# Storing half-turn diagonal pairs once in the cross-attention convolution, with four transpose buffers and banks for its query tiles

A Trainium2 kernel in raw Bass, reviewed for correctness before it was run.

## The reference

~~~python
import numpy as np
import jax
import jax.numpy as jnp
def _softmax(x, axis=-1):
    return jax.nn.softmax(x, axis=axis)
def _gelu(x):
    return jax.nn.gelu(x, approximate=True)
def _silu(x):
    return jax.nn.silu(x)
def _sigmoid(x):
    return jax.nn.sigmoid(x)
def _layernorm(x, axis=-1, eps=1e-05):
    m = jnp.mean(x, axis=axis, keepdims=True)
    v = jnp.var(x, axis=axis, keepdims=True)
    return (x - m) / jnp.sqrt(v + eps)
def _scatter_add(tgt, idx, src, axis=0):
    return tgt.at[idx].add(src)
def _segment_sum(src, seg, n):
    return jax.ops.segment_sum(src, seg, n)
kernel_name = 'mk_decoder_preln_d1_seqx_r4_133749'
def setup_inputs(seed: int=0):
    np.random.seed(seed)
    _w = jnp.asarray
    def _rec_inputs():
        import jax
        import jax.numpy as jnp
        _rk = jax.random.key(seed)
        x = 0.0003765 + 1 * jax.random.normal(jax.random.fold_in(_rk, 1), (8, 256, 512), jnp.float32)
        _lenS = 256 - jax.random.randint(jax.random.fold_in(_rk, 7), (8,), 0, max(1, 256 // 4) + 1, jnp.int32)
        _lenS2 = 256 - jax.random.randint(jax.random.fold_in(_rk, 8), (8,), 0, max(1, 256 // 4) + 1, jnp.int32)
        _ctx_2048P = jax.random.normal(jax.random.fold_in(_rk, 11), (8, 16, 512), jnp.float32)
        _ctx_2048c = jax.random.dirichlet(jax.random.fold_in(_rk, 511), 0.3 * jnp.ones((16,), jnp.float32), (8, 256))
        _ctx_2048t = jnp.einsum('bsk,bkd->bsd', _ctx_2048c, _ctx_2048P)
        _ctx_2048t = _ctx_2048t * jax.lax.rsqrt(jnp.mean(jnp.square(_ctx_2048t)) + 1e-12) * 0.953939
        ctx_2048 = -0.000292821 + 1.00034 * (_ctx_2048t + 0.3 * jax.random.normal(jax.random.fold_in(_rk, 611), (8, 256, 512), jnp.float32))
        return (x, ctx_2048)
    x, ctx_2048 = _rec_inputs()
    def _L0_attn_setup():
        import jax, jax.numpy as jnp
        import numpy as np
        import math
        N_HEADS = 32
        N_GROUPS = 8
        D_HEAD = 64
        D_MODEL = 512
        def _rope(x):
            S, D = (x.shape[-2], x.shape[-1])
            inv_freq = 1.0 / 10000.0 ** (jnp.arange(0, D, 2, dtype=jnp.float32) / D)
            freqs = jnp.arange(S, dtype=jnp.float32)[:, None] * inv_freq[None, :]
            cos = jnp.repeat(jnp.cos(freqs), 2, axis=-1)
            sin = jnp.repeat(jnp.sin(freqs), 2, axis=-1)
            x2 = x.reshape(*x.shape[:-1], D // 2, 2)
            rot = jnp.stack([-x2[..., 1], x2[..., 0]], axis=-1).reshape(x.shape)
            return x * cos + rot * sin
        key = jax.random.key(seed)
        ks = jax.random.split(key, 6)
        hidden_states = jax.random.normal(ks[0], (2, 512, D_MODEL), dtype=jnp.float32)
        s = 0.02
        Wq = jax.random.normal(ks[1], (D_MODEL, N_HEADS * D_HEAD), dtype=jnp.float32) * s
        Wk = jax.random.normal(ks[2], (D_MODEL, N_GROUPS * D_HEAD), dtype=jnp.float32) * s
        Wv = jax.random.normal(ks[3], (D_MODEL, N_GROUPS * D_HEAD), dtype=jnp.float32) * s
        Wo = jax.random.normal(ks[4], (N_HEADS * D_HEAD, D_MODEL), dtype=jnp.float32) * s
        bo = jnp.zeros((D_MODEL,), dtype=jnp.float32)
        return {'hidden_states': hidden_states, 'Wq': Wq, 'Wk': Wk, 'Wv': Wv, 'Wo': Wo, 'bo': bo}
    _L0_attn_all = _L0_attn_setup()
    _L0_attn_in = {k: v for k, v in _L0_attn_all.items() if k in ('Wq', 'Wk', 'Wv', 'Wo', 'bo')}
    del _L0_attn_all
    def _L0_xattn_setup():
        import jax, jax.numpy as jnp
        import numpy as np
        key = jax.random.key(seed)
        k1, k2, k3, k4, k5 = jax.random.split(key, 5)
        B, D_MODEL, L = (2, 256, 512)
        HEAD_DIM = 8
        H = D_MODEL // HEAD_DIM
        return {'k': jax.random.normal(k1, (B, D_MODEL, L), dtype=jnp.float32), 'v': jax.random.normal(k2, (B, D_MODEL, L), dtype=jnp.float32), 'q': jax.random.normal(k3, (B, D_MODEL, L), dtype=jnp.float32), 'ssm_kernel': jax.random.normal(k4, (H, L), dtype=jnp.float32), 'D': jax.random.normal(k5, (H,), dtype=jnp.float32), 'head_dim': HEAD_DIM}
    _L0_xattn_all = _L0_xattn_setup()
    _L0_xattn_in = {k: v for k, v in _L0_xattn_all.items() if k in ('ssm_kernel', 'D')}
    del _L0_xattn_all
    def _L0_ffn_setup():
        import jax, jax.numpy as jnp
        import numpy as np
        GROUP_SIZE = 64
        def ternary_quant(w_fp32, g=GROUP_SIZE):
            w = w_fp32.astype(jnp.bfloat16)
            w_g = w.reshape(-1, g)
            scale = jnp.clip(jnp.mean(jnp.abs(w_g), axis=-1, keepdims=True), 1e-08, None)
            q = jnp.clip(jnp.round(w_g / scale), -1, 1)
            w_hat = (q * scale).reshape(w.shape)
            return w + jax.lax.stop_gradient(w_hat - w)
        def rms_norm(x):
            eps = jnp.finfo(x.dtype).eps.astype(jnp.float32)
            xf = x.astype(jnp.float32)
            inv = jax.lax.rsqrt(jnp.mean(xf * xf, axis=-1, keepdims=True) + eps)
            return (xf * inv).astype(x.dtype)
        key = jax.random.key(seed)
        k1, k2, k3 = jax.random.split(key, 3)
        B, S, D = (2, 512, 512)
        H = 4 * D
        x = jax.random.normal(k1, (B, S, D), dtype=jnp.float32).astype(jnp.bfloat16)
        w_gate_up = jax.random.normal(k2, (2 * H, D), dtype=jnp.float32) * 0.02
        w_proj = jax.random.normal(k3, (D, H), dtype=jnp.float32) * 0.02
        return {'x': x, 'w_gate_up': w_gate_up, 'w_proj': w_proj}
    _L0_ffn_all = _L0_ffn_setup()
    _L0_ffn_in = {k: v for k, v in _L0_ffn_all.items() if k in ('w_gate_up', 'w_proj')}
    del _L0_ffn_all
    return {'x': x, 'ctx_2048': ctx_2048, 'L0_attn_Wq': _L0_attn_in['Wq'], 'L0_attn_Wk': _L0_attn_in['Wk'], 'L0_attn_Wv': _L0_attn_in['Wv'], 'L0_attn_Wo': _L0_attn_in['Wo'], 'L0_attn_bo': _L0_attn_in['bo'], 'L0_xattn_ssm_kernel': _L0_xattn_in['ssm_kernel'], 'L0_xattn_D': _L0_xattn_in['D'], 'L0_ffn_w_gate_up': _L0_ffn_in['w_gate_up'], 'L0_ffn_w_proj': _L0_ffn_in['w_proj']}
def reference(x, ctx_2048, L0_attn_Wq, L0_attn_Wk, L0_attn_Wv, L0_attn_Wo, L0_attn_bo, L0_xattn_ssm_kernel, L0_xattn_D, L0_ffn_w_gate_up, L0_ffn_w_proj):
    import jax
    import jax.numpy as jnp
    def _L0_attn_ref(hidden_states, Wq, Wk, Wv, Wo, bo):
        import jax, jax.numpy as jnp
        import numpy as np
        import math
        N_HEADS = 32
        N_GROUPS = 8
        D_HEAD = 64
        D_MODEL = 512
        def _rope(x):
            S, D = (x.shape[-2], x.shape[-1])
            inv_freq = 1.0 / 10000.0 ** (jnp.arange(0, D, 2, dtype=jnp.float32) / D)
            freqs = jnp.arange(S, dtype=jnp.float32)[:, None] * inv_freq[None, :]
            cos = jnp.repeat(jnp.cos(freqs), 2, axis=-1)
            sin = jnp.repeat(jnp.sin(freqs), 2, axis=-1)
            x2 = x.reshape(*x.shape[:-1], D // 2, 2)
            rot = jnp.stack([-x2[..., 1], x2[..., 0]], axis=-1).reshape(x.shape)
            return x * cos + rot * sin
        N, S, _ = hidden_states.shape
        n_rep = N_HEADS // N_GROUPS
        q = (hidden_states @ Wq).reshape(N, S, N_HEADS, D_HEAD).transpose(0, 2, 1, 3)
        k = (hidden_states @ Wk).reshape(N, S, N_GROUPS, D_HEAD).transpose(0, 2, 1, 3)
        v = (hidden_states @ Wv).reshape(N, S, N_GROUPS, D_HEAD).transpose(0, 2, 1, 3)
        q = _rope(q)
        k = _rope(k)
        k = jnp.repeat(k, n_rep, axis=1)
        v = jnp.repeat(v, n_rep, axis=1)
        scores = jnp.einsum('bhsd,bhtd->bhst', q, k)
        slopes = 2.0 ** (-(jnp.arange(1, N_HEADS + 1, dtype=jnp.float32) * 8.0 / N_HEADS))
        pos = jnp.arange(S, dtype=jnp.float32)
        alibi = -jnp.abs(pos[:, None] - pos[None, :])[None] * slopes[:, None, None]
        scores = (scores + alibi[None]) / math.sqrt(D_HEAD)
        scores = 30.0 * jnp.tanh(scores / 30.0)
        causal = jnp.tril(jnp.ones((S, S), dtype=bool))
        scores = jnp.where(causal[None, None], scores, -jnp.inf)
        probs = jax.nn.softmax(scores, axis=-1)
        ctx = jnp.einsum('bhst,bhtd->bhsd', probs, v)
        ctx = ctx.transpose(0, 2, 1, 3).reshape(N, S, N_HEADS * D_HEAD)
        return ctx @ Wo + bo
    def _L0_xattn_ref(k, v, q, ssm_kernel, D, head_dim):
        import jax, jax.numpy as jnp
        import numpy as np
        B, HD, L = k.shape
        H = HD // head_dim
        fft_size = 2 * L
        k_ = k.reshape(B, H, head_dim, L)
        v_ = v.reshape(B, H, head_dim, L)
        q_ = q.reshape(B, H, head_dim, L)
        kv = jnp.einsum('bhil,bhjl->bijhl', k_, v_)
        kv_f = jnp.fft.rfft(kv, n=fft_size)
        kernel_f = jnp.fft.rfft(ssm_kernel, n=fft_size)
        y = jnp.fft.irfft(kv_f * kernel_f, n=fft_size)[..., :L]
        out = y + kv * D[None, None, None, :, None]
        out = jnp.einsum('bijhl,bhil->bjhl', out, q_)
        out = jnp.transpose(out, (0, 2, 1, 3)).reshape(B, H * head_dim, L)
        return out.astype(k.dtype)
    def _L0_ffn_ref(x, w_gate_up, w_proj):
        import jax, jax.numpy as jnp
        import numpy as np
        GROUP_SIZE = 64
        def ternary_quant(w_fp32, g=GROUP_SIZE):
            w = w_fp32.astype(jnp.bfloat16)
            w_g = w.reshape(-1, g)
            scale = jnp.clip(jnp.mean(jnp.abs(w_g), axis=-1, keepdims=True), 1e-08, None)
            q = jnp.clip(jnp.round(w_g / scale), -1, 1)
            w_hat = (q * scale).reshape(w.shape)
            return w + jax.lax.stop_gradient(w_hat - w)
        def rms_norm(x):
            eps = jnp.finfo(x.dtype).eps.astype(jnp.float32)
            xf = x.astype(jnp.float32)
            inv = jax.lax.rsqrt(jnp.mean(xf * xf, axis=-1, keepdims=True) + eps)
            return (xf * inv).astype(x.dtype)
        wq_gu = ternary_quant(w_gate_up)
        gu = jnp.einsum('bsd,hd->bsh', x, wq_gu)
        gate, up = jnp.split(gu, 2, axis=-1)
        h = jax.nn.silu(gate) * up
        hn = rms_norm(h)
        wq_p = ternary_quant(w_proj)
        return jnp.einsum('bsh,dh->bsd', hn, wq_p)
    x = x + _L0_attn_ref(_layernorm(x, axis=-1), L0_attn_Wq, L0_attn_Wk, L0_attn_Wv, L0_attn_Wo, L0_attn_bo)
    x = x + _L0_xattn_ref(ctx_2048, ctx_2048, _layernorm(x, axis=-1), L0_xattn_ssm_kernel, L0_xattn_D, 8)
    x = x + _L0_ffn_ref(_layernorm(x, axis=-1), L0_ffn_w_gate_up, L0_ffn_w_proj)
    return x
_drawn_inputs = setup_inputs
def setup_inputs(seed=0):
    import zlib
    import numpy as np
    out = dict(_drawn_inputs(seed))
    spreads = {'L0_attn_bo': (0.0, 0.1)}
    factors = {'L0_attn_Wq': 4.55, 'L0_attn_Wk': 4.544, 'L0_ffn_w_gate_up': 5.229, 'L0_ffn_w_proj': 5.222}
    for name, (base, spread) in spreads.items():
        noise = np.random.default_rng([zlib.crc32(name.encode()), seed]).standard_normal(out[name].shape)
        drawn = base * np.exp(spread * noise) if base else spread * noise
        out[name] = jnp.asarray(drawn.astype(out[name].dtype))
    for name, factor in factors.items():
        out[name] = (out[name] * factor).astype(out[name].dtype)
    return out
~~~

## The kernel before

This version passed the check below.

Parts that the change does not touch are left out, as marked.

~~~python
from contextlib import ExitStack
import concourse.bass as bass
import numpy as np
from concourse import mybir
F32 = mybir.dt.float32
F16 = mybir.dt.float16
BF16 = mybir.dt.bfloat16
I32 = mybir.dt.int32
ALU = mybir.AluOpType
ACT = mybir.ActivationFunctionType
AX_X = mybir.AxisListType.X
AX_XY = mybir.AxisListType.XY
ABSMAX = bass.bass_isa.ReduceOp.absmax
P = 128
B, S, D = 8, 256, 512
TT = S // P
DB = D // P
NH, NG, DH = 32, 8, 64
REP = NH // NG
QT, KT = NH // 2, NG // 2
KV = NG * DH
CB = NH * DH // P
CAUSAL = S + P
HM, HD = 32, 8
ND = HD // 2 + 1
WRAP = HD + ND - 1
LB = D // P
HID = 4 * D
HB = HID // P
GROUP = 64
AHEAD = 4
WQT = (2 * HID * D + D * HID) // (P * 512) // B
GUT = 2 * HID // P // B
LN_EPS = 1e-5
RMS_EPS = float(np.finfo(np.float32).eps)
ACT_SCALE = 2.0 ** 8
W_TOP = 2.0 ** 13
QK_DOWN = 2.0 ** -16
V_DOWN = 2.0 ** -17
SQ = 32
Q_PIECES, O_PIECES = 4, 8
RING = 3
CAP = 30.0
SLOPES = [float(np.float32(2.0) ** np.float32(-(h + 1) * 8.0 / NH)) for h in range(NH)]
def decoder_layer(nc, x, ctx_pairs, wq, wk, wv, wo, bo, kern, dcoef, w_gu, w_p, rope_cos, rope_sin, dist, ident, out):
    x2_d = nc.dram_tensor("x2_scratch", (B * S, D), F32).ap()
    kpad_d = nc.dram_tensor("kernel_padded", (HM, P + D), F32).ap()
    guq_d = nc.dram_tensor("gate_up_ternary", (2 * HID, D), BF16).ap()
    pq_d = nc.dram_tensor("proj_ternary", (D, HID), BF16).ap()
# ... lines 50 to 56 left out
    with ExitStack() as stack:
        def sem(name):
            return stack.enter_context(nc.semaphore(name))
        def sb_in(where):
            return lambda name, shape, dt=F32: where.enter_context(nc.sbuf_tensor(name, shape, dt))
        sb = sb_in(stack)
        bank = stack.enter_context(nc.psum_tensor("bank", [P, 8, 512], F32))
        ident_s = sb("ident_s", [P, P])
        ln_stats = sb("ln_stats", [P, TT, 6])
        ln_mv = sb("ln_mv", [P, TT, 2])
# ... lines 67 to 69 left out
        with ExitStack() as p1:
# ... lines 71 to 88 left out
            dist_s = sb1("dist_s", [P, CAUSAL])
            bo_s = sb1("bo_s", [P, D])
            rsum = sb1("rsum", [P, 2 * S])
            rsumT = sb1("rsumT", [P, 2 * S])
            rinv = sb1("rinv", [P, 2 * S // SQ])
            ctx32 = sb1("ctx32", [P, 2, 2, S])
            wmax = sb1("wmax", [P, 4])
            wmax_piece = sb1("wmax_piece", [P, Q_PIECES + O_PIECES])
            wtop = sb1("wtop", [P, 4])
            wpow = sb1("wpow", [P, 4])
            winv = sb1("winv", [P, 4])
            wscale = sb1("wscale", [P, 4])
            cap_scale = sb1("cap_scale", [P, 1])
            dist_scale = sb1("dist_scale", [P, 1])
            undo_o = sb1("undo_o", [P, 1])
            dcol = sb1("dcol", [HM, 1])
            gsum = sb1("gsum", [P, WQT, 512 // GROUP])
            gscale = sb1("gscale", [P, WQT, 512 // GROUP], BF16)
            gthr = sb1("gthr", [P, WQT, 512 // GROUP])
            w_bf = sb1("w_bf", [P, WQT, 512], BF16)
            wffn = sb1("wffn", [P, WQT, 512])
        with ExitStack() as p2:
            sb2 = sb_in(p2)
            x2r = sb2("x2r", [P, B * TT, D])
            hbuf = sb2("hbuf", [P, TT, D])
            ln2_stats = sb2("ln2_stats", [P, B * TT, 6])
            ln2_mv = sb2("ln2_mv", [P, B * TT, 2])
            ln2_var = sb2("ln2_var", [P, B * TT])
            ln2_rstd = sb2("ln2_rstd", [P, B * TT])
            kv = sb2("kv", [P, 2, LB * B, ND * HD])
            cpair = sb2("cpair", [P, AHEAD, LB * B, WRAP])
            toep = sb2("toep", [P, AHEAD, D])
            outT = sb2("outT", [P, LB, B, HM, HD])
            with ExitStack() as p2a:
                sb2a = sb_in(p2a)
                qT = sb2a("qT", [P, LB, B, HM, WRAP])
                prod = sb2a("prod", [P, LB * B, HD, HD])
                guT = sb2a("guT", [P, DB, 2 * HID], BF16)
                pT = sb2a("pT", [P, HB, D], BF16)
                sqsum = sb2a("sqsum", [P, 2, 2 * S])
                sumT = sb2a("sumT", [P, S])
                mean = sb2a("mean", [P, S // SQ])
                rms = sb2a("rms", [P, S // SQ])
                rmsT = sb2a("rmsT", [P, S])
                ones = sb2a("ones", [P, P])
            with ExitStack() as p3:
                sb3 = sb_in(p3)
                stage = sb3("stage", [P, LB, S])
                h3_hi = sb3("h3_hi", [P, 2, DB, S], F16)
                h3_lo = sb3("h3_lo", [P, 2, DB, S], F16)
                silu = sb3("silu", [P, 2, 2 * S])
                hid = sb3("hid", [P, 2, HB, S])
                hn_hi = sb3("hn_hi", [P, HB, S], F16)
                square = toep[:, 0:2, :]
                hn_lo = kv[:].rearrange("p a c n -> p (a c n)").bitcast(F16)[:, 0:HB * S].rearrange("p (c s) -> p c s", c=HB)
        wq_raw = region_o[:].rearrange("p (k n) -> p k n", k=DB)
        wo_parts = region_o[:].bitcast(F16).rearrange("p (v c n) -> p v c n", v=2, c=CB)
# ... lines 146 to 148 left out
        sc = region_c[:].rearrange("p (n h c) -> p n h c", n=3, h=REP)
        kpad = w_bf[0:HM].rearrange("p t n -> p (t n)").bitcast(F32)[:, 0:P + D]
        wffn_parts = wffn[:].rearrange("p t n -> p (t n)").bitcast(BF16).rearrange("p (v t n) -> p v t n", v=2, t=WQT)
        wo_raw = wffn[:, 0:4].rearrange("p (v c) n -> p v c n", v=2)
        w_by, w_ternary = wffn_parts[:, 0], wffn_parts[:, 1]
        I_K, I_V, I_Q, I_O = range(4)
        q_cols = [slice(c * (NH * DH // Q_PIECES), (c + 1) * (NH * DH // Q_PIECES)) for c in range(Q_PIECES)]
        o_rows = [slice(c * (CB // O_PIECES), (c + 1) * (CB // O_PIECES)) for c in range(O_PIECES)]
        k_cols, v_cols = slice(NH * DH, NH * DH + KV), slice(NH * DH + KV, NH * DH + 2 * KV)
        W_PIECES = {
            I_K: [(wk_raw, w_hi[:, :, k_cols], w_lo[:, :, k_cols])],
# ... lines 160 to 163 left out
        FIRST = {I_K: 0, I_V: 1, I_Q: 2, I_O: 2 + Q_PIECES}
# ... lines 165 to 262 left out
        N_ROPE, N_CONST = 2, 2
        QUANT_STORES = 16 * (1 + WQT - GUT)
        STEPS = NG + 2
        PREP_AT, TURN_AT = 0, 1
        WO_SCALED = O_PIECES // 2
        OUT_AT, TURN3_AT = 1, 4
        PLACED_K, PLACED_Q = 16 * 8, 16 * 4
        QUANT_STEPS = 11
        THRESHOLDS, DIGITS = 4, 8
        TURN = 512
        GU_TURNS = 2 * HID // TURN
        TURNS = GU_TURNS + HID // TURN
        K_BANK = 4
# ... lines 276 to 283 left out
        def _(sp):
# ... lines 285 to 297 left out
            def store_x2(b):
                sp.wait_ge(x2_ready, TT * (b + 1))
                sp.dma_start(x2_t[b], xres[:]).then_inc(x2_stored, 16)
            def load_piece(n, dst, src):
                sp.dma_start(dst, src).then_inc(w_in[n], 16)
            sp.dma_start(ident_s[:], ident).then_inc(ident_in, 16)
            load_x(0)
            load_piece(FIRST[I_K], wk_raw, wk.rearrange("(k p) n -> p k n", p=P))
# ... lines 306 to 319 left out
            load_x(1)
            def place(dst, src, v, done):
                for rows in (0, P // 2):
                    to, at = rows + (1 - v) * DH // 2, rows + v * DH // 2
                    sp.dma_start(dst[to:to + DH // 2], src[at:at + DH // 2]).then_inc(done, 16)
            def place_parts(b):
                sp.wait_ge(k_lo_done, 2 * (b + 1))
# ... lines 327 to 352 left out
            def load_head(h, p):
                src = bass.AP(kpad_d.tensor, h * (P + D) + 1, [[1, P], [1, D]])
                sp.dma_start(toep[:, p, :], src).then_inc(toep_in[p], 16)
                sp.dma_start(cpair[:, p], ctx_pairs[h]).then_inc(toep_in[p], 16)
            def turn_over(b):
# ... lines 358 to 370 left out
            def load_x2(tiles):
                rows = x2_d[tiles.start * P:tiles.stop * P]
                sp.dma_start(x2r[:, tiles, :], rows.rearrange("(n p) d -> p n d", p=P)).then_inc(x2r_in, 16)
            sp.wait_ge(v_filled, TT * B)
            load_x2(slice(0, (B - 2) * TT))
# ... lines 376 to 387 left out
            with sp.Fori(0, B) as b:
                sp.wait_ge(y_done, TT * (b + 1))
                sp.dma_start(out_t[b], x2r[:, bass.ds(TT * b, TT), :]).then_inc(out_stored, 16)
            sp.wait_ge(out_stored, 16 * B)
        @block.tensor
        def _(pe):
            def split_product(dst, pairs, first, last):
                n = len(pairs)
                for k, ((lh, ll), (rh, rl)) in enumerate(pairs):
# ... lines 397 to 400 left out
            def turn(b, i):
                pe.wait_ge(ln_done, TT * b + i + 1)
                for k in range(DB):
                    mm = pe.transpose(bank[:, i, k * P:(k + 1) * P], xin[:, i, k * P:(k + 1) * P], ident_s[:])
                mm.then_inc(t_filled, 1)
            def feature_tile(dst, col):
                return split_product(dst, [((w_hi[:, k, col:col + P], w_lo[:, k, col:col + P]), (hT_hi[:, k, :], hT_lo[:, k, :]))
                                           for k in range(DB)], True, True)
            def project_keys(b):
# ... lines 410 to 412 left out
                for u in range(2):
                    for t in range(2):
                        mm = feature_tile(bank[:, K_BANK + u, t * S:(t + 1) * S], NH * DH + (2 * u + t) * P)
                    mm.then_inc(k_filled, 1)
            def project_queries(b, units):
                for u in units:
# ... lines 419 to 422 left out
                    for t in range(2):
                        mm = feature_tile(bank[:, u % 2, t * S:(t + 1) * S], (2 * u + t) * P)
                    mm.then_inc(q_filled, 1)
            def project_values(b, at=0):
                for i in range(TT):
                    if at == 0:
                        pe.wait_ge(q_parts, NG * (b + 1) - 1 + i)
                    mm = split_product(bank[:, at + i, :],
                                       [((hT_hi[:, k, i * P:(i + 1) * P], hT_lo[:, k, i * P:(i + 1) * P]),
                                         (w_hi[:, k, NH * DH + KV:], w_lo[:, k, NH * DH + KV:])) for k in range(DB)],
                                       True, True)
                    mm.then_inc(v_filled, 1)
            def scores(b, g, first):
                if g == 0:
# ... lines 437 to 444 left out
                for h in range(REP):
# ... lines 446 to 450 left out
                    mm = pe.matmul(bank[:, 2 + h, S:CAUSAL], low[:, P:S], q[:, P:S], start=False, stop=True)
                    mm.then_inc(sc_filled, 1)
            def values(b, g, last):
                pe.wait_ge(masked, NG * b + g + 1)
# ... lines 455 to 464 left out
                for o in range(2):
                    dst = bank[:, pv_bank(g) + o, :].rearrange("p (h s) -> p h s", h=2)
                    pe.matmul(dst, v1[:, 0, g, :], sc[:, n, o:REP:2, 0:S], start=True, stop=False)
                    mm = pe.matmul(dst[:, :, P:S], v1[:, 1, g, :], sc[:, n, o:REP:2, S:CAUSAL], start=False, stop=True)
                    mm.then_inc(pv_filled, 1)
            def output(b, i):
                if i == 0:
# ... lines 472 to 474 left out
                mm = split_product(bank[:, 6 + i, :],
                                   [((ctx_hi[:, c, cols], ctx_lo[:, c, cols]), (wo_hi[:, c, :], wo_lo[:, c, :]))
                                    for c in range(CB)], True, True)
                mm.then_inc(wo_filled, 1)
            def attend(b, first=False, last=False):
                for step in range(STEPS):
# ... lines 481 to 494 left out
                    project_queries(b + 1, range(2, NG))
                    project_values(b + 1)
            pe.wait_ge(ident_in, 16)
            for i in range(TT):
                turn(0, i)
            pe.wait_ge(w_lo_done, FIRST[I_K] + 1)
            project_keys(0)
            pe.wait_ge(w_lo_done, FIRST[I_V] + 1)
            project_values(0, at=2)
            for c in range(Q_PIECES):
                pe.wait_ge(w_lo_done, FIRST[I_Q] + c + 1)
                project_queries(0, range(NG // Q_PIECES * c, NG // Q_PIECES * (c + 1)))
            pe.wait_ge(fills, 2)
            attend(0, first=True)
            pe.wait_ge(wo_lo_done, O_PIECES)
            with pe.Fori(1, B - 1) as b:
                attend(b)
            attend(B - 1, last=True)
            for i in range(TT):
                output(B - 1, i)
            def convolve(h, n):
                p = n % 2
                pe.wait_ge(kv_ready, h + 1)
                for l in range(LB):
                    dst = bank[:, 4 * p + l, :].rearrange("p (b c) -> p b c", c=HD * HD)[:, :, 0:ND * HD]
                    for m in range(l + 1):
                        d = l - m
                        mm = pe.matmul(dst, toep[:, n, d * P:(d + 1) * P], kv[:, p, m * B:(m + 1) * B, :],
                                       start=(m == 0), stop=(m == l))
                mm.then_inc(y_filled, 1)
            convolve(0, 0)
            with pe.Fori(0, B) as b:
                for i in range(TT):
                    pe.wait_ge(h2_done, TT * b + i + 1)
                    for k in range(LB):
                        mm = pe.transpose(bank[:, 6 + i, k * P:(k + 1) * P], hbuf[:, i, k * P:(k + 1) * P], ident_s[:])
                    mm.then_inc(t2_filled, 1)
            pe.wait_ge(qT_free, TT * B)
            convolve(1, 1)
            for h in range(2, AHEAD):
                pe.wait_ge(y_free, h - 1)
                convolve(h, h)
            with pe.Fori(1, HM // AHEAD) as q:
                for n in range(AHEAD):
                    pe.wait_ge(y_free, AHEAD * q + n - 1)
                    convolve(AHEAD * q + n, n)
            def turn_out(b):
                pe.wait_ge(staged, b + 1)
                for i in range(TT):
                    for k in range(LB):
                        mm = pe.transpose(bank[:, 6 + i, k * P:(k + 1) * P], stage[:, k, i * P:(i + 1) * P], ident_s[:])
                    mm.then_inc(to_filled, 1)
            def turn_h3(b):
                for i in range(TT):
                    pe.wait_ge(h3_done, TT * b + i + 1)
                    for k in range(DB):
                        mm = pe.transpose(bank[:, 6 + i, k * P:(k + 1) * P], hbuf[:, i, k * P:(k + 1) * P], ident_s[:])
                    mm.then_inc(t3_filled, 1)
            def up(b, p, n, guarded):
                if n == 0:
# ... lines 555 to 557 left out
                for half in range(2):
                    for t in range(2):
                        dst = bank[:, 2 * half + n % 2, t * S:(t + 1) * S]
                        col = half * HID + (2 * n + t) * P
                        for k in range(DB):
                            pe.matmul(dst, guT[:, k, col:col + P], h3_hi[:, p, k, :], start=(k == 0), stop=False)
                            mm = pe.matmul(dst, guT[:, k, col:col + P], h3_lo[:, p, k, :], start=False, stop=(k == DB - 1))
                mm.then_inc(up_filled, 1)
            def sum_squares(b, p, guarded):
                pe.wait_ge(sqsum_done, HB // 2 * (b + 1))
                if guarded:
                    pe.wait_ge(y_done, TT * b)
                for t in range(2):
                    mm = pe.matmul(bank[:, 4, 0:S], ones[:], sqsum[:, p, t * S:(t + 1) * S], start=(t == 0), stop=(t == 1))
                mm.then_inc(sum_filled, 1)
            def down(b):
                for c in range(HB):
                    if c % 4 == 0:
                        pe.wait_ge(hn_lo_done, 4 * b + c // 4 + 1)
                    for i in range(TT):
# ... lines 578 to 580 left out
                        if c == HB - 1:
                            mm.then_inc(down_filled, 1)
            def ffn(b, p, first=False, last=False):
                for n in range(HB // 2):
# ... lines 585 to 607 left out
        def _(act):
# ... lines 609 to 688 left out
                high_ctx(b, NG - 1)
                if not last:
                    high_queries(b + 1, range(2, NG))
                if not last:
                    project(b + 1)
            high_weight(I_K, 0)
            for i in range(TT):
                high(0, i)
            high_weight(I_V, 0)
            act.wait_ge(fills, 2)
            project(0, at=2)
            for c in range(Q_PIECES):
                high_weight(I_Q, c)
                if c == 1:
                    high_keys(0)
            high_queries(0, range(NG))
            act.wait_ge(w_lo_done, FIRST[I_O])
            attend(0, first=True)
            with act.Fori(1, B - 1) as b:
                attend(b)
            attend(B - 1, last=True)
            round_share(B - 1)
            spread(B - 1, gthr, THRESHOLDS)
            spread(B - 1, gscale, DIGITS)
            with act.Fori(0, B) as b:
                for i in range(TT):
                    act.wait_ge(t2_filled, TT * b + i + 1)
                    src = bank[:, 6 + i, :].rearrange("p (l h r) -> p l h r", l=LB, r=HD)
                    dst = qT[:, :, bass.ds(b, 1), i * (HM // TT):(i + 1) * (HM // TT), :].rearrange("p l a h r -> p l (a h) r")
                    act.copy(dst[:, :, :, 0:HD], src)
                    act.copy(dst[:, :, :, HD:WRAP], src[:, :, :, 0:WRAP - HD]).then_inc(qT_free, 1)
            act.wait_ge(quant_stored, QUANT_STORES * B)
            for n in range(TURNS):
                act.wait_ge(y_filled, n * (HM // TURNS) + 2)
                if n:
                    act.wait_ge(tern_in, 16 * n)
                if n < GU_TURNS:
                    rows = slice(n * TURN, (n + 1) * TURN)
                    act.dma_start_transpose(guT[:, :, rows], guq_d[rows]).then_inc(tern_in, 16)
                else:
                    cols = slice((n - GU_TURNS) * TURN, (n - GU_TURNS + 1) * TURN)
                    act.dma_start_transpose(pT[:, cols.start // P:cols.stop // P, :], pq_d[:, cols]).then_inc(tern_in, 16)
            def stage_out(b):
                act.copy(stage[:].rearrange("p l (h r) -> p l h r", r=HD),
                         outT[:, :, bass.ds(b, 1), :, :].rearrange("p l a h r -> p l (a h) r")).then_inc(staged, 1)
            def high3(b, p):
                for i in range(TT):
                    act.wait_ge(t3_filled, TT * b + i + 1)
                    act.activation(h3_hi[:, p, :, i * P:(i + 1) * P], bank[:, 6 + i, :].rearrange("p (k s) -> p k s", k=DB),
                                   ACT.Copy, scale=ACT_SCALE).then_inc(h3_hi_done, 1)
            def square_of(b, p, n, first):
                act.wait_ge(hid_done, HB // 2 * b + n + 1)
                if n >= 2 or not first:
# ... lines 742 to 747 left out
            def ffn(b, p, first=False, last=False):
# ... lines 749 to 760 left out
                square_of(b, p, HB // 2 - 1, first)
            act.wait_ge(mix_done, HM + 1)
            stage_out(0)
            high3(0, 0)
# ... lines 765 to 774 left out
        def _(dve):
            def statistics(src, i, n):
                dve.bn_stats(ln_stats[:, i, :], src).then_inc(ln_step, 1)
                wait_apart(dve, ln_step, 2 * n + 1)
                dve.bn_aggr(ln_mv[:, i, :], ln_stats[:, i, :]).then_inc(ln_step, 1)
            def standardise(dst, src, i, n, done):
                dve.wait_ge(rstd_done, n + 1)
                dve.tensor_scalar(dst, src, ln_mv[:, i, 0:1], ln_rstd[:, i:i + 1], ALU.subtract, ALU.mult).then_inc(done, 1)
            def prepare(b):
                dve.wait_ge(xin_in, 16 * (b + 1))
# ... lines 785 to 794 left out
            def rotate(n, u, cos, sin, parts_done):
# ... lines 796 to 800 left out
                dve.tensor_tensor(parts[lower, n, 1], src[upper], table(sin, upper), ALU.mult)
                dve.tensor_tensor(parts[upper, n, 1], src[lower], table(sin, lower), ALU.mult).then_inc(parts_done, 1)
            def rotate_keys(b, first=False):
                if not first:
# ... lines 805 to 832 left out
            def normalise(b, g, first):
# ... lines 834 to 850 left out
                last.then_inc(pv_free, 1)
            def output(b, i, dst=None):
                if i == 0:
                    dve.wait_ge(xres_in, 16 * (b + 1))
                dve.wait_ge(wo_filled, TT * b + i + 1)
                scratch = ctx32[:].rearrange("p a h s -> p (a h s)")[:, i * D:(i + 1) * D]
                dve.scalar_tensor_tensor(scratch, bank[:, 6 + i, :], undo_o[:], bo_s[:], ALU.mult, ALU.add).then_inc(wo_undone, 1)
                dve.wait_ge(wo_undone, TT * b + i + 1)
                dve.tensor_tensor(xres[:, i, :] if dst is None else dst, xres[:, i, :], scratch, ALU.add).then_inc(x2_ready, 1)
                if i == TT - 1:
                    dve.sem_inc(pv_free, 1)
# ... lines 862 to 876 left out
            def find_scale(n):
# ... lines 878 to 885 left out
                dve.wait_ge(wscale_step, 4 * n + 3)
                dve.tensor_scalar(wscale[:, one], winv[:, one], W_TOP, None, ALU.mult).then_inc(wscale_step, 1)
            def low_weight(n, c):
                raw, hi, lo = W_PIECES[n][c]
                dve.wait_ge(w_hi_done, FIRST[n] + c + 1)
                dve.scalar_tensor_tensor(lo, raw, wscale[:, n:n + 1], hi, ALU.mult, ALU.subtract).then_inc(w_lo_done, 1)
            def weigh_wo(step):
                if step < WO_SCALED:
# ... lines 894 to 897 left out
                if step == WO_SCALED:
                    find_scale(I_O)
                    dve.tensor_scalar(undo_o[:], wpow[:, I_V:I_V + 1], wpow[:, I_O:I_O + 1],
                                      1.0 / (ACT_SCALE * W_TOP * W_TOP * V_DOWN), ALU.mult, ALU.mult).then_inc(undo_done, 1)
            def statistics2(n):
                step = 2 * B * TT + 2 * n
                dve.bn_stats(ln2_stats[:, n, :], x2r[:, n, :]).then_inc(ln_step, 1)
                dve.wait_ge(ln_step, step + 1)
                dve.bn_aggr(ln2_mv[:, n, :], ln2_stats[:, n, :]).then_inc(ln_step, 1)
            def find_thresholds(f):
                base = QUANT_STEPS * f
# ... lines 909 to 911 left out
                dve.wait_ge(quant_step, base + 1)
                dve.tensor_scalar(gscale[:], gsum[:], 1.0 / GROUP, 1e-8, ALU.mult, ALU.max).then_inc(quant_step, 1)
                dve.wait_ge(quant_step, base + 2)
                dve.tensor_scalar(gthr[:], gscale[:], 257.0 / 512.0, None, ALU.mult).then_inc(quant_step, 1)
                dve.wait_ge(quant_step, base + 3)
                cut = gthr[:].bitcast(I32)
# ... lines 918 to 928 left out
            def scale_digits(f):
                base = QUANT_STEPS * f
                dve.wait_ge(spread_done, 2 * f + 2)
                dve.tensor_tensor(w_ternary, w_ternary, w_by, ALU.mult).then_inc(quant_step, 1)
                dve.wait_ge(quant_step, base + DIGITS + 1)
                dve.tensor_tensor(w_by, w_ternary, w_bf[:], ALU.subtract).then_inc(quant_step, 1)
# ... lines 935 to 994 left out
            dve.tensor_scalar(cap_scale[:], wpow[:, I_K:I_K + 1], wpow[:, I_Q:I_Q + 1], by / (DH ** 0.5 * CAP),
                              ALU.mult, ALU.mult)
            dve.tensor_scalar(dist_scale[:], winv[:, I_K:I_K + 1], winv[:, I_Q:I_Q + 1], 1.0 / by, ALU.mult, ALU.mult
                              ).then_inc(undo_done, 1)
            dve.memset(kpad[:, 0:P], 0.0).then_inc(kpad_step, 1)
# ... lines 1000 to 1011 left out
            dve.tensor_tensor(kpad[:, P:P + 1], kpad[:, P:P + 1], dcol[:], ALU.add).then_inc(kpad_step, 1)
            dve.wait_ge(consts_in, 16 * N_CONST)
            dve.wait_ge(undo_done, 1)
            dve.tensor_scalar(dist_s[:], dist_s[:], dist_scale[:], None, ALU.mult).then_inc(undo_done, 1)
            dve.wait_ge(undo_done, 2)
            dve.wait_ge(w_lo_done, FIRST[I_Q])
            dve.sem_inc(pv_free, 1)
            attend(0, first=True)
            with dve.Fori(1, B - 1) as b:
                attend(b)
            attend(B - 1, last=True)
            find_thresholds(B - 1)
            find_digits(B - 1)
            scale_digits(B - 1)
            for i in range(TT):
                output(B - 1, i, x2r[:, (B - 1) * TT + i, :])
            for i in range(TT):
                dve.wait_ge(x2_ready, TT * (B - 1) + i + 1)
                statistics2((B - 1) * TT + i)
            for n in range(B * TT):
                if n == 0:
                    dve.wait_ge(rstd_done, B + 1)
                if n == (B - 1) * TT:
                    dve.wait_ge(rstd_done, B + 2)
                if n >= 2:
                    dve.wait_ge(qT_free, n - 1)
                dve.tensor_scalar(hbuf[:, n % 2, :], x2r[:, n, :], ln2_mv[:, n, 0:1], ln2_rstd[:, n:n + 1],
                                  ALU.subtract, ALU.mult).then_inc(h2_done, 1)
            dve.wait_ge(qT_free, TT * B)
            dve.sem_inc(mix_done, 1)
            with dve.Fori(0, HM // 2) as hp:
                for p in range(2):
                    h = 2 * hp + p
                    dve.wait_ge(y_filled, h + 1)
                    y = bank[:, 4 * p:4 * p + 4, :].rearrange("p l (b n r) -> p (l b) n r", b=B, r=HD)
                    q = qT[:, :, :, bass.ds(h, 1), :].rearrange("p l b a r -> p (l b) (a r)")
                    q_ahead = bass.AP(q.tensor, q.offset, [q.ap[0], [HM * WRAP, LB * B], [1, ND], [1, HD]])
                    dve.wait_ge(mix_done, h + 1)
                    dve.tensor_tensor(prod[:, :, :, 0:ND].rearrange("p c r n -> p c n r"), y[:, :, 0:ND, :], q_ahead, ALU.mult)
                    for n in range(1, ND - 1):
                        for lo_r, hi_r, to in ((0, HD - n, n), (HD - n, HD, 0)):
                            last = dve.tensor_tensor(prod[:, :, to:to + hi_r - lo_r, ND - 1 + n], y[:, :, n, lo_r:hi_r],
                                                     q[:, :, lo_r:hi_r], ALU.mult)
                    last.then_inc(y_free, 1)
                    dve.wait_ge(y_free, h + 1)
                    dve.tensor_reduce(outT[:, :, :, bass.ds(h, 1), :].rearrange("p l b a r -> p (l b) (a r)"), prod[:], AX_X,
                                      ALU.add).then_inc(mix_done, 1)
            def residual(b):
                for i in range(TT):
                    tok = x2r[:, bass.ds(TT * b + i, 1), :].rearrange("p a d -> p (a d)")
                    dve.wait_ge(to_filled, TT * b + i + 1)
                    dve.tensor_tensor(tok, bank[:, 6 + i, :], tok, ALU.add).then_inc(x3_done, 1)
                    wait_apart(dve, x3_done, TT * b + i + 1)
                    statistics(tok, i, 2 * B * TT + TT * b + i)
            def residual_standardised(b):
                for i in range(TT):
                    tok = x2r[:, bass.ds(TT * b + i, 1), :].rearrange("p a d -> p (a d)")
                    standardise(hbuf[:, i, :], tok, i, B + 2 + b, h3_done)
            def low3(b, p):
                for i in range(TT):
                    dve.wait_ge(h3_hi_done, TT * b + i + 1)
                    dve.scalar_tensor_tensor(h3_lo[:, p, :, i * P:(i + 1) * P], bank[:, 6 + i, :].rearrange("p (k s) -> p k s", k=DB),
                                             ACT_SCALE, h3_hi[:, p, :, i * P:(i + 1) * P], ALU.mult, ALU.subtract
                                             ).then_inc(h3_lo_done, 1)
            def gated(b, p, n):
                dve.wait_ge(silu_done, HB // 2 * b + n + 1)
                dve.scalar_tensor_tensor(hid[:, p, 2 * n:2 * n + 2, :].rearrange("p a s -> p (a s)"), bank[:, 2 + n % 2, :],
                                         1.0 / ACT_SCALE, silu[:, n % 2], ALU.mult, ALU.mult).then_inc(hid_done, 1)
            def mean_square(b):
                dve.wait_ge(sum_filled, b + 1)
                dve.transpose(sumT[:], bank[:, 4, 0:S]).then_inc(sum_turned, 1)
                wait_apart(dve, sum_turned, b + 1)
                dve.tensor_scalar(mean[:], sumT[:].rearrange("p (n c) -> p n c", c=SQ)[:, :, 0], 1.0 / (HID * ACT_SCALE ** 2),
                                  RMS_EPS / ACT_SCALE ** 2, ALU.mult, ALU.add).then_inc(mean_done, 1)
            def spread_rms(b):
                wait_apart(dve, rms_done, b + 1)
                dve.transpose(rmsT[:], rms[:].unsqueeze(2).to_broadcast([P, S // SQ, SQ])).then_inc(rms_turned, 1)
            def scaled(b, p, q):
# ... lines 1090 to 1092 left out
                h = hid[:, p, 4 * q:4 * q + 4, :]
                dve.tensor_tensor(h, h, rmsT[:].unsqueeze(1).to_broadcast([P, 4, S]), ALU.mult).then_inc(hn_done, 1)
            def low_hidden(b, p, q):
                dve.wait_ge(hn_hi_done, 4 * b + q + 1)
                rows = slice(4 * q, 4 * q + 4)
                dve.tensor_tensor(hn_lo[:, rows, :], hid[:, p, rows, :], hn_hi[:, rows, :], ALU.subtract).then_inc(hn_lo_done, 1)
            def finish(b):
                for i in range(TT):
                    tok = x2r[:, bass.ds(TT * b + i, 1), :].rearrange("p a d -> p (a d)")
                    dve.wait_ge(down_filled, TT * b + i + 1)
                    dve.scalar_tensor_tensor(tok, bank[:, 4 + i, :], 1.0 / ACT_SCALE, tok, ALU.mult, ALU.add).then_inc(y_done, 1)
            def ffn(b, p, first=False, last=False):
                for n in range(HB // 2):
# ... lines 1106 to 1120 left out
                if not first:
                    finish(b - 1)
            dve.wait_ge(mix_done, HM + 1)
            dve.memset(ones[:], 1.0).then_inc(ones_done, 1)
            residual(0)
# ... lines 1126 to 1141 left out
        def _(pool):
            def deviation(n, steps=None, mv=ln_mv, var=ln_var, rstd=ln_rstd, tiles=slice(0, TT)):
                wait_apart(pool, ln_step, 2 * TT * (n + 1) if steps is None else steps)
                v, r = var[:, tiles], rstd[:, tiles]
# ... lines 1146 to 1197 left out
                    if u <= 2:
                        low_ctx(b, NG - 3 + u)
                if not last:
                    low_queries(b + 1, NG - 1)
            pool.memset(exponent[:], -0.5).then_inc(fills, 1)
            pool.memset(v1[:, :, :, DH:P], 1.0).then_inc(fills, 1)
            pool.wait_ge(fills, 1)
            deviation(0)
            for n in (I_K, I_V, I_Q):
                largest(n)
            for u in range(NG):
                add_parts(0, u)
                if u:
                    low_queries(0, u - 1, first=True)
            low_queries(0, NG - 1)
            attend(0, first=True)
            with pool.Fori(1, B - 1) as b:
                attend(b)
            attend(B - 1, last=True)
            def products(n):
                p = n % 2
                c = cpair[:, n]
                ahead = bass.AP(c.tensor, c.offset, [c.ap[0], [WRAP, LB * B], [1, ND], [1, HD]])
                here = c[:, :, 0:HD].unsqueeze(2).to_broadcast([P, LB * B, ND, HD])
                pool.tensor_tensor(kv[:, p].rearrange("p c (n r) -> p c n r", r=HD), here, ahead, ALU.mult).then_inc(kv_ready, 1)
            early, rest = slice(0, (B - 1) * TT), slice((B - 1) * TT, B * TT)
            deviation(B, 2 * (B * TT + early.stop), ln2_mv, ln2_var, ln2_rstd, early)
            pool.wait_ge(toep_in[0], 32)
            products(0)
            deviation(B + 1, 2 * (B * TT + rest.stop), ln2_mv, ln2_var, ln2_rstd, rest)
            pool.wait_ge(toep_in[1], 32)
            products(1)
            for n in range(2, AHEAD):
                pool.wait_ge(toep_in[n], 32)
                pool.wait_ge(y_filled, n - 1)
                products(n)
            with pool.Fori(1, HM // AHEAD) as q:
                for n in range(AHEAD):
                    pool.wait_ge(toep_in[n], 32 * (q + 1))
                    pool.wait_ge(y_filled, AHEAD * q + n - 1)
                    products(n)
            def accumulate(b, p, n):
                wait_apart(pool, square_done, HB // 2 * b + n + 1)
                if n == 0:
                    pool.tensor_copy(sqsum[:, p], square[:, 0]).then_inc(sqsum_done, 1)
                else:
                    pool.wait_ge(sqsum_done, HB // 2 * b + n)
                    pool.tensor_tensor(sqsum[:, p], sqsum[:, p], square[:, n % 2], ALU.add).then_inc(sqsum_done, 1)
            def inverse_rms(b):
# ... lines 1247 to 1257 left out
            ffn(1, 1)
            with pool.Fori(1, B // 2 - 1) as i:
                ffn(2 * i, 0)
                ffn(2 * i + 1, 1)
# ... lines 1262 to 1264 left out
def shape_constants():
    inv_freq = (1.0 / np.float32(10000.0) ** (np.arange(0, DH, 2, dtype=np.float32) / np.float32(DH))).astype(np.float32)
    freqs = inv_freq[:, None] * np.arange(S, dtype=np.float32)[None, :]
    cos = np.tile(np.cos(freqs).astype(np.float32), (4, 1)) * np.float32(QK_DOWN)
    sin = np.tile(np.sin(freqs).astype(np.float32), (4, 1)) * np.float32(QK_DOWN)
# ... lines 1270 to 1273 left out
def kernel(x, ctx_2048, L0_attn_Wq, L0_attn_Wk, L0_attn_Wv, L0_attn_Wo, L0_attn_bo, L0_xattn_ssm_kernel, L0_xattn_D,
           L0_ffn_w_gate_up, L0_ffn_w_proj):
    import concourse.bacc as bacc
    from concourse.bass_utils import run_bass_kernel_spmd
    def by_tiles(w, heads):
        w = np.asarray(w)
        return w.reshape(D, KT, 2, heads, DH // 2, 2).transpose(0, 1, 3, 5, 2, 4).reshape(D, -1)
# ... lines 1281 to 1290 left out
    aps = [nc.dram_tensor(n, a.shape, mybir.dt.from_np(a.dtype), kind="ExternalInput").ap() for n, a in arrays.items()]
    out = nc.dram_tensor("out", (B, S, D), F32, kind="ExternalOutput").ap()
# ... lines 1293 to 1296 left out
~~~

## The change

Each head's key–value product is symmetric, so the half-turn diagonal holds only four distinct products. The change keeps four full diagonals plus four "opposite" products, cutting each head's convolution columns from 40 to 36 and the wrapped copies of queries and context from 12 to 11 elements. The SBUF this frees pays for a four-slot `hbuf`. With PSUM banks 4 to 7, standardising, transposing and copying the query tiles can then run four tiles deep instead of two.

~~~diff
--- before.py
+++ after.py
@@ -21,9 +21,10 @@
 KV = NG * DH
 CB = NH * DH // P
 CAUSAL = S + P
 HM, HD = 32, 8
-ND = HD // 2 + 1
+ND = HD // 2
+NP = HD * ND + HD // 2
 WRAP = HD + ND - 1
 LB = D // P
 HID = 4 * D
 HB = HID // P
@@ -109,14 +110,14 @@
             wffn = sb1("wffn", [P, WQT, 512])
         with ExitStack() as p2:
             sb2 = sb_in(p2)
             x2r = sb2("x2r", [P, B * TT, D])
-            hbuf = sb2("hbuf", [P, TT, D])
+            hbuf = sb2("hbuf", [P, 2 * TT, D])
             ln2_stats = sb2("ln2_stats", [P, B * TT, 6])
             ln2_mv = sb2("ln2_mv", [P, B * TT, 2])
             ln2_var = sb2("ln2_var", [P, B * TT])
             ln2_rstd = sb2("ln2_rstd", [P, B * TT])
-            kv = sb2("kv", [P, 2, LB * B, ND * HD])
+            kv = sb2("kv", [P, 2, LB * B, NP])
             cpair = sb2("cpair", [P, AHEAD, LB * B, WRAP])
             toep = sb2("toep", [P, AHEAD, D])
             outT = sb2("outT", [P, LB, B, HM, HD])
             with ExitStack() as p2a:
@@ -515,20 +516,20 @@
             def convolve(h, n):
                 p = n % 2
                 pe.wait_ge(kv_ready, h + 1)
                 for l in range(LB):
-                    dst = bank[:, 4 * p + l, :].rearrange("p (b c) -> p b c", c=HD * HD)[:, :, 0:ND * HD]
+                    dst = bank[:, 4 * p + l, :].rearrange("p (b c) -> p b c", c=HD * HD)[:, :, 0:NP]
                     for m in range(l + 1):
                         d = l - m
                         mm = pe.matmul(dst, toep[:, n, d * P:(d + 1) * P], kv[:, p, m * B:(m + 1) * B, :],
                                        start=(m == 0), stop=(m == l))
                 mm.then_inc(y_filled, 1)
             convolve(0, 0)
-            with pe.Fori(0, B) as b:
-                for i in range(TT):
-                    pe.wait_ge(h2_done, TT * b + i + 1)
+            with pe.Fori(0, B // 2) as b:
+                for i in range(2 * TT):
+                    pe.wait_ge(h2_done, 2 * TT * b + i + 1)
                     for k in range(LB):
-                        mm = pe.transpose(bank[:, 6 + i, k * P:(k + 1) * P], hbuf[:, i, k * P:(k + 1) * P], ident_s[:])
+                        mm = pe.transpose(bank[:, 4 + i, k * P:(k + 1) * P], hbuf[:, i, k * P:(k + 1) * P], ident_s[:])
                     mm.then_inc(t2_filled, 1)
             pe.wait_ge(qT_free, TT * B)
             convolve(1, 1)
             for h in range(2, AHEAD):
@@ -709,13 +710,14 @@
             attend(B - 1, last=True)
             round_share(B - 1)
             spread(B - 1, gthr, THRESHOLDS)
             spread(B - 1, gscale, DIGITS)
-            with act.Fori(0, B) as b:
-                for i in range(TT):
-                    act.wait_ge(t2_filled, TT * b + i + 1)
-                    src = bank[:, 6 + i, :].rearrange("p (l h r) -> p l h r", l=LB, r=HD)
-                    dst = qT[:, :, bass.ds(b, 1), i * (HM // TT):(i + 1) * (HM // TT), :].rearrange("p l a h r -> p l (a h) r")
+            with act.Fori(0, B // 2) as pair:
+                for i in range(2 * TT):
+                    act.wait_ge(t2_filled, 2 * TT * pair + i + 1)
+                    src = bank[:, 4 + i, :].rearrange("p (l h r) -> p l h r", l=LB, r=HD)
+                    heads = slice(i % TT * (HM // TT), (i % TT + 1) * (HM // TT))
+                    dst = qT[:, :, bass.ds(2 * pair + i // TT, 1), heads, :].rearrange("p l a h r -> p l (a h) r")
                     act.copy(dst[:, :, :, 0:HD], src)
                     act.copy(dst[:, :, :, HD:WRAP], src[:, :, :, 0:WRAP - HD]).then_inc(qT_free, 1)
             act.wait_ge(quant_stored, QUANT_STORES * B)
             for n in range(TURNS):
@@ -1032,27 +1034,31 @@
                 if n == 0:
                     dve.wait_ge(rstd_done, B + 1)
                 if n == (B - 1) * TT:
                     dve.wait_ge(rstd_done, B + 2)
-                if n >= 2:
-                    dve.wait_ge(qT_free, n - 1)
-                dve.tensor_scalar(hbuf[:, n % 2, :], x2r[:, n, :], ln2_mv[:, n, 0:1], ln2_rstd[:, n:n + 1],
+                if n >= 2 * TT:
+                    dve.wait_ge(qT_free, n - 2 * TT + 1)
+                dve.tensor_scalar(hbuf[:, n % (2 * TT), :], x2r[:, n, :], ln2_mv[:, n, 0:1], ln2_rstd[:, n:n + 1],
                                   ALU.subtract, ALU.mult).then_inc(h2_done, 1)
             dve.wait_ge(qT_free, TT * B)
             dve.sem_inc(mix_done, 1)
             with dve.Fori(0, HM // 2) as hp:
                 for p in range(2):
                     h = 2 * hp + p
                     dve.wait_ge(y_filled, h + 1)
-                    y = bank[:, 4 * p:4 * p + 4, :].rearrange("p l (b n r) -> p (l b) n r", b=B, r=HD)
+                    pairs = bank[:, 4 * p:4 * p + 4, :].rearrange("p l (b x) -> p (l b) x", b=B)
+                    y = pairs[:, :, 0:ND * HD].rearrange("p c (n r) -> p c n r", r=HD)
+                    opposite = pairs[:, :, ND * HD:NP]
                     q = qT[:, :, :, bass.ds(h, 1), :].rearrange("p l b a r -> p (l b) (a r)")
                     q_ahead = bass.AP(q.tensor, q.offset, [q.ap[0], [HM * WRAP, LB * B], [1, ND], [1, HD]])
                     dve.wait_ge(mix_done, h + 1)
-                    dve.tensor_tensor(prod[:, :, :, 0:ND].rearrange("p c r n -> p c n r"), y[:, :, 0:ND, :], q_ahead, ALU.mult)
-                    for n in range(1, ND - 1):
+                    dve.tensor_tensor(prod[:, :, :, 0:ND].rearrange("p c r n -> p c n r"), y, q_ahead, ALU.mult)
+                    for n in range(1, ND):
                         for lo_r, hi_r, to in ((0, HD - n, n), (HD - n, HD, 0)):
-                            last = dve.tensor_tensor(prod[:, :, to:to + hi_r - lo_r, ND - 1 + n], y[:, :, n, lo_r:hi_r],
-                                                     q[:, :, lo_r:hi_r], ALU.mult)
+                            dve.tensor_tensor(prod[:, :, to:to + hi_r - lo_r, ND - 1 + n], y[:, :, n, lo_r:hi_r],
+                                              q[:, :, lo_r:hi_r], ALU.mult)
+                    for to, of in ((0, ND), (ND, 0)):
+                        last = dve.tensor_tensor(prod[:, :, to:to + ND, HD - 1], opposite, q[:, :, of:of + ND], ALU.mult)
                     last.then_inc(y_free, 1)
                     dve.wait_ge(y_free, h + 1)
                     dve.tensor_reduce(outT[:, :, :, bass.ds(h, 1), :].rearrange("p l b a r -> p (l b) (a r)"), prod[:], AX_X,
                                       ALU.add).then_inc(mix_done, 1)
@@ -1218,9 +1224,10 @@
                 p = n % 2
                 c = cpair[:, n]
                 ahead = bass.AP(c.tensor, c.offset, [c.ap[0], [WRAP, LB * B], [1, ND], [1, HD]])
                 here = c[:, :, 0:HD].unsqueeze(2).to_broadcast([P, LB * B, ND, HD])
-                pool.tensor_tensor(kv[:, p].rearrange("p c (n r) -> p c n r", r=HD), here, ahead, ALU.mult).then_inc(kv_ready, 1)
+                pool.tensor_tensor(kv[:, p, :, 0:ND * HD].rearrange("p c (n r) -> p c n r", r=HD), here, ahead, ALU.mult)
+                pool.tensor_tensor(kv[:, p, :, ND * HD:NP], c[:, :, 0:ND], c[:, :, ND:HD], ALU.mult).then_inc(kv_ready, 1)
             early, rest = slice(0, (B - 1) * TT), slice((B - 1) * TT, B * TT)
             deviation(B, 2 * (B * TT + early.stop), ln2_mv, ln2_var, ln2_rstd, early)
             pool.wait_ge(toep_in[0], 32)
             products(0)
~~~

## The check

The check is the build for the chip, then a run in the instruction-level simulator with its race detector on. The run must end, and the outputs must be finite and agree with the reference within bounds. The ways it can end:

A. it passes
B. a data race: two accesses to the same memory (SBUF, PSUM or DRAM) that nothing orders, a PSUM bank conflict among them
C. a semaphore race: a wait that different increments can meet, or an increment or clear that is not ordered with a wait and can change what the wait sees
D. deadlock or hang: instructions wait on each other for ever, whether the build finds the cycle, the simulator stops, or the run times out
E. NaN or inf turns up in an output or on the way
F. wrong values: finite, but they differ from the reference by more than the check allows
G. a read of memory that was never written or still holds another tile's data, or an access out of bounds
H. the build refuses the kernel: no space, an operand or instruction that the hardware rules do not allow, or a check of the builder such as low-precision accumulation
I. the chip stops the program with an error

## The review, before the run

**Algebra of the pairs (safe).** `ND = 4`, `NP = 36`, `WRAP = 11`.
- The Pool's `ahead` pattern reaches element 3 + 7 = 10, inside 11. The second Pool product gives `c[r]*c[r+4]` for r = 0..3.
- In `prod`, slots 0..3 come from `q_ahead`, slots 4..6 from `ND - 1 + n`, and slot 7 from the two `opposite` products. All eight slots of all eight outputs are written before `tensor_reduce`.
- `convolve` writes columns 0:36 of each 64-column group, and the readers take 0:32 and 32:36. No unwritten PSUM is read.

**hbuf and banks 4..7 (safe).**
- Tile n reuses the slot and bank of tile n-4, so `qT_free` must be at least n-3. The code waits on `n - 2 * TT + 1`, which is n-3.
- PE waits `2 * TT * b + i + 1`, and ACT uses the same numbering for `t2_filled`. Totals stay at 16.
- `convolve(0, 0)` uses banks 0..3. `convolve(1, 1)` uses banks 4..7 after `qT_free >= 16`.
- The batch index `2 * pair + i // TT` and the `i % TT` heads are right.

**Pool's two products (probably safe).** Only the second increments `kv_ready`. Each Pool core runs them in order, and neither reads the other's output. The wait on `y_filled` stands before both.

**hn_lo over kv (safe).** It needs 8192 bytes, and `kv` now has 2·32·36·4 = 9216.

**Total space (safe).** `hbuf` grows by 4096. `kv`, `cpair` and `qT` shrink by 1024, 512 and 4096. The phase-two total falls by 1536 bytes.

**p3 laid over p2a (not safe).** `p2a` closes before `p3` opens, so `stage` begins at the address of `qT`. Of the `p2a` tensors, `guT` and later ones stay live through the feed-forward phase, so `p3` may only cover `qT` and `prod`.
- Before: `qT` is 4·8·32·12·4 = 49152 and `prod` is 8192, in total 57344.
- `p3`: `stage`, `h3_hi`, `h3_lo` and `silu` are 4096 each, `hid` is 32768 and `hn_hi` is 8192, in total 57344. The old fit was exact.
- After: `qT` is 4·8·32·11·4 = 45056, so `qT` plus `prod` is 53248. The last 4096 bytes of `hn_hi` now lie on the first 4096 bytes of `guT`.

Rows 8..15 of `hn_hi` therefore cover `guT[:, 0, 0:2048]`, which is every gate column of the first contraction block. Row 8+n is exactly what `up(b, p, n)` reads with `half = 0`, `k = 0`.

The rounded hidden values of batch b-1 are produced while PE runs the `up` steps of batch b. `hn_hi_done`, `hn_lo_done` and `finish(b - 1)` inside `ffn(b)` show that pipelining. PE can be about two steps ahead of ACT, limited by the paired banks `n % 2`. No semaphore is meant to order the write of `hn_hi` rows 12..15 after the `up(b, p, 7)` reads of `guT`. Unless the last quarter happens to follow the final `up_filled` wait, the two accesses are unordered.

If that order holds by luck, the weights are still destroyed. F16 values near 256 read as BF16 are about 2^57 and above, so a later batch's gate, if computed from them, would be enormous and its square could overflow to inf.

**Shift against phase one (doubtful).** `kv`, `cpair` and `toep` start 4096, 3072 and 2560 bytes later than before. `toep` and `cpair` are prefetched during the end of attention. The phase-one tensors beneath them are not shown, so the shift may also touch something still live.

**Least trust:** the end of `hn_hi` against the start of `guT`.

Chances: A 4%, B 58%, C 1%, D 1%, E 18%, F 14%, G 2%, H 2%, I 0%.

Forecast: B

## The result

The version failed with a data race.

~~~text
RaceCondition: Single-core race (core 0)
WRITE(hn_hi) without proper synchronization with prior op READ(guT) which is PE instruction #5108, but this WRITE is only synchronized with PE instructions through #5106.
Prior Instruction I-3045 :  PE Matmult out=[dt.float32@bank_set:[[4096, 128], [1, 256]]] in=[dt.float16@h3_lo_set+1024:[[2048, 128], [1, 256]], dt.bfloat16@guT_set+1536:[[16384, 128], [1, 128]]] start_tensor_calc=False stop_tensor_calc=False tile_size=(128, 128) tile_position=(0, 0) 
Current Instruction I-5524 : ACT TensorCopy wait:S[hn_done]>=4 out=[dt.float16@hn_hi_set+3072:[[4096, 128], [1, 1024]]] in=[dt.float32@hid_set+3072:[[8192, 128], [1, 1024]]]  update:S[hn_hi_done]++1
~~~

## The repair

A later version passed the same check. Against the failing version:

~~~diff
--- before.py
+++ after.py
@@ -128,19 +128,19 @@
                 pT = sb2a("pT", [P, HB, D], BF16)
                 sqsum = sb2a("sqsum", [P, 2, 2 * S])
                 sumT = sb2a("sumT", [P, S])
                 mean = sb2a("mean", [P, S // SQ])
                 rms = sb2a("rms", [P, S // SQ])
                 rmsT = sb2a("rmsT", [P, S])
                 ones = sb2a("ones", [P, P])
             with ExitStack() as p3:
                 sb3 = sb_in(p3)
-                stage = sb3("stage", [P, LB, S])
+                stage = hbuf[:, TT:, :].rearrange("p a d -> p (a d)").rearrange("p (l s) -> p l s", l=LB)
                 h3_hi = sb3("h3_hi", [P, 2, DB, S], F16)
                 h3_lo = sb3("h3_lo", [P, 2, DB, S], F16)
                 silu = sb3("silu", [P, 2, 2 * S])
                 hid = sb3("hid", [P, 2, HB, S])
                 hn_hi = sb3("hn_hi", [P, HB, S], F16)
                 square = toep[:, 0:2, :]
                 hn_lo = kv[:].rearrange("p a c n -> p (a c n)").bitcast(F16)[:, 0:HB * S].rearrange("p (c s) -> p c s", c=HB)
         wq_raw = region_o[:].rearrange("p (k n) -> p k n", k=DB)
         wo_parts = region_o[:].bitcast(F16).rearrange("p (v c n) -> p v c n", v=2, c=CB)
@@ -725,19 +725,19 @@
                 if n:
                     act.wait_ge(tern_in, 16 * n)
                 if n < GU_TURNS:
                     rows = slice(n * TURN, (n + 1) * TURN)
                     act.dma_start_transpose(guT[:, :, rows], guq_d[rows]).then_inc(tern_in, 16)
                 else:
                     cols = slice((n - GU_TURNS) * TURN, (n - GU_TURNS + 1) * TURN)
                     act.dma_start_transpose(pT[:, cols.start // P:cols.stop // P, :], pq_d[:, cols]).then_inc(tern_in, 16)
             def stage_out(b):
-                act.copy(stage[:].rearrange("p l (h r) -> p l h r", r=HD),
+                act.copy(stage.rearrange("p l (h r) -> p l h r", r=HD),
                          outT[:, :, bass.ds(b, 1), :, :].rearrange("p l a h r -> p l (a h) r")).then_inc(staged, 1)
             def high3(b, p):
                 for i in range(TT):
                     act.wait_ge(t3_filled, TT * b + i + 1)
                     act.activation(h3_hi[:, p, :, i * P:(i + 1) * P], bank[:, 6 + i, :].rearrange("p (k s) -> p k s", k=DB),
                                    ACT.Copy, scale=ACT_SCALE).then_inc(h3_hi_done, 1)
             def square_of(b, p, n, first):
                 act.wait_ge(hid_done, HB // 2 * b + n + 1)
                 if n >= 2 or not first:
~~~

## Which parts matter

Each of these was run through the same check:

- only the part of the repair at lines 137 to 137 (from `stage = sb3("stage", [P, LB, S])`) of the failing version: passed the check
- only the part of the repair at lines 734 to 734 (from `act.copy(stage[:].rearrange("p l (h r) -> p l h r", r=HD),`) of the failing version: failed with a data race, as before

## Why

**The layout.** `p2a` closes before `p3` opens, so `p3` is laid over the same SBUF bytes as `p2a`. The overlay is sound only while `p3` fits inside `qT` plus `prod`. The next tensor, `guT`, holds the gate and up weights, which the feed-forward phase still reads.

Bytes per partition, from the start of both regions:

- `p3` needs 4096 each for `stage`, `h3_hi`, `h3_lo` and `silu`, then 32768 for `hid` and 8192 for `hn_hi`. The sum is 57344, and `hn_hi` is 49152 to 57344.
- Before the change, `qT` with `WRAP` = 12 was 49152 and `prod` 8192, also 57344. The fit was exact.
- `ND = HD // 2` makes `WRAP` 11, so `qT` is 45056 and `guT` starts at 53248. The upper 4096 bytes of `hn_hi`, rows 8 to 15, now lie on `guT`.

The shorter `qT` is correct for its own use. The fault is that its size also set where `guT` begins.

**The message.** The offsets decode as follows.

- The ACT write goes to `hn_hi_set+3072`, 1024 elements: rows 12 to 15. Its source `hid_set+3072` is half p = 0. The wait `S[hn_done]>=4` fits batch 0, the last quarter.
- The PE read takes `guT_set+1536`: k = 0, columns 1536 to 1663. With `col = half * HID + (2 * n + t) * P` that is half 0, n = 6, t = 0. `h3_lo_set+1024` is half p = 1. So the read belongs to an `up` step of the next batch.
- Element e of `guT` is element 2048 + e of `hn_hi`. Element 1536 falls at 3584, which is row 14 and inside the written rows.

ACT is still rounding batch 0's hidden values while PE runs the next batch's `up` steps. ACT's known order reaches PE instruction #5106, and the read is #5108. Nothing orders the two, because the code treats them as separate tensors.

**Order would not be enough.** `guT` is filled once, by `dma_start_transpose` before the feed-forward loop, and no line shown fills it again. Even an ordered write would leave hidden values in place of weights for later batches. A semaphore alone would therefore quiet the race and leave wrong weights (not run).

**The repair.** `stage` becomes a view of `hbuf[:, TT:, :]`, which holds 2·512 = 1024 fp32 elements, exactly the size of `stage`. `p3` falls to 53248, equal to the new `qT` plus `prod`, and `hn_hi` ends where `guT` begins. The overlap itself is gone, so this is a cure.

The view is free for that use. In the lines shown, the upper two slots of `hbuf` serve only the query tiles, which are finished before `mix_done` can reach `HM + 1`. In the feed-forward phase `h3` uses slots 0 and 1 only.

The run of parts agrees: line 137 alone passed. Line 734, `stage[:]` to `stage`, failed as before when applied alone and plays no part in the cure.

**Not settled.** The message names one pair of accesses, so it does not show whether the write of rows 8 to 11 also raced or which wrong values would have come out. It prints no addresses; the contiguous layout is inferred from the declared sizes. That inference agrees with the message and with the repair.

## On a chip

Yes: the overlap is in SBUF itself, so rounded hidden values would replace gate weights that no shown line reloads, and a PE read near the write could see old or new bytes. This rests on the code's layout and on the Trainium skill's architecture overview, which says that unsynchronised concurrent access to one memory by independent engines is a real hazard. No chip run is shown.

## The review in hindsight

The review was right, and the deciding step was to total both sides of the overlay instead of stopping at the phase-two sum. It had just found that the whole "falls by 1536 bytes", which looks safe. It then asked which `p2a` tensors are still live under `p3`, and compared 57344 with 53248.

It also mapped `hn_hi` rows 8 to 15 onto `guT[:, 0, 0:2048]` and stated that row 8+n is what `up(b, p, n)` reads. The tool's offsets confirm this with row 14 and n = 6.

Choosing B over E or F rested on the pipelining of batches: ACT rounds batch b-1 while PE runs `up` of batch b, with no semaphore meant to join the two. It allowed that the order might hold by luck, and gave E and F most of the remaining weight. The tool settled that point.

Its path to inf was not run. Its doubt about the later start of `kv`, `cpair` and `toep` turned out harmless: the repair leaves them where they were, and the check passes.

## What to carry to other kernels

When one scope of tensors is laid over another by closing and opening stacks, shrinking a tensor in the first scope moves every later tensor toward the overlay. Sum both sides again after any size change, up to the first tensor that is still live, even when total use goes down. If two names share bytes and one of them holds weights that are loaded only once and still have to be read, move one of them; added ordering alone does not bring the weights back.
